# A change to a kernel

A Trainium2 kernel in Tile. Each change is traced through the code before it is run; then its result is given, and at the end why.

## The inputs

From the reference program:

~~~python
kernel_name = 'mk_adj_preln_d4_adj_256_d86bb6'
~~~

The reference program's inputs, by name, type and shape:

~~~text
x: float32 [128, 64, 256]
adj: float32 [64, 64]
L0_gnn_W1: float32 [512, 256]
L0_gnn_b1: float32 [512]
L0_gnn_g1: float32 [512]
L0_gnn_be1: float32 [512]
L0_gnn_W2: float32 [256, 512]
L0_gnn_b2: float32 [256]
L0_gnn_g2: float32 [256]
L0_gnn_be2: float32 [256]
L1_gnn_Wg0: float32 [256, 256]
L1_gnn_bg0: float32 [256]
L1_gnn_Wg1: float32 [256, 256]
L1_gnn_bg1: float32 [256]
L1_gnn_Wih: float32 [4, 1024, 256]
L1_gnn_Whh: float32 [4, 1024, 256]
L1_gnn_bih: float32 [4, 1024]
L1_gnn_bhh: float32 [4, 1024]
L2_gnn_Wqkv: float32 [256, 768]
L2_gnn_Wo: float32 [256, 256]
L3_gnn_W: float32 [256, 768]
~~~

## The kernel

This version passes the check below.

~~~python
from contextlib import ExitStack
import concourse.bass as bass
import concourse.tile as tile
from concourse import mybir
from concourse.masks import make_identity
from concourse._compat import with_exitstack
F32 = mybir.dt.float32
AF = mybir.ActivationFunctionType
OP = mybir.AluOpType
AX = mybir.AxisListType
P = 128
EPS = 1e-5
NEG = -1e30
@with_exitstack
def kernel_body(
    ctx: ExitStack,
    tc: tile.TileContext,
    x: bass.AP,
    adj: bass.AP,
    adj_t: bass.AP,
    w1t: bass.AP,
    w2t: bass.AP,
    bn1: bass.AP,
    bn2: bass.AP,
    wg0: bass.AP,
    wg1: bass.AP,
    bg0: bass.AP,
    bg1: bass.AP,
    wih_t: bass.AP,
    whh_t: bass.AP,
    bih: bass.AP,
    bhh: bass.AP,
    wqkv: bass.AP,
    wo: bass.AP,
    w3: bass.AP,
    out: bass.AP,
):
    nc = tc.nc
    B, T, D = x.shape
    H0 = w1t.shape[1]
    KD = D // P
    KH = H0 // P
    G = 4 * D
    KG = G // P
    SKIP = wih_t.shape[0]
    HEADS = 4
    HD = D // HEADS
    CH = 512
    NJ = CH // P
    NB = CH // T
    NCH = B * T // CH
    SUP = 2
    assert 2 * T == P and D == 2 * P and HD * 2 == P and NCH % SUP == 0
    xr = x.rearrange("b t d -> (b t) d").rearrange("(c j p) d -> c p j d", j=NJ, p=P)
    outr = out.rearrange("b t d -> (b t) d").rearrange("(c j p) d -> c p j d", j=NJ, p=P)
    const = ctx.enter_context(tc.tile_pool(name="const", bufs=1))
    res = ctx.enter_context(tc.tile_pool(name="res", bufs=1))
    psum = ctx.enter_context(tc.tile_pool(name="psum", bufs=8, space=bass.MemoryType.PSUM))
    small = ctx.enter_context(tc.tile_pool(name="small", bufs=4))
    def pool(name, bufs, side="left"):
        stack = ExitStack()
        return stack.enter_context(tc.tile_pool(name=name, bufs=bufs, side=side,
                                                reuse_waits="tile")), stack.close
    def bank(name):
        return psum.tile([P, CH], F32, tag="ps", name=name)
    ident = const.tile([P, P], F32, name="ident")
    make_identity(nc, ident)
    mhalf = const.tile([P, 8], F32, name="mhalf")
    nc.vector.memset(mhalf, -0.5)
    def rsqrt(dst, src, eps):
        nc.gpsimd.tensor_scalar(dst, src, eps, None, op0=OP.add)
        nc.gpsimd.tensor_tensor(dst, dst, mhalf[:, : dst.shape[1]], OP.pow)
    adj_bd = const.tile([P, P], F32, name="adj_bd")
    adjt_bd = const.tile([P, P], F32, name="adjt_bd")
    nc.vector.memset(adj_bd, 0.0)
    nc.vector.memset(adjt_bd, 0.0)
    ahat_t = const.tile([P, P], F32, name="ahat_t")
    mask2 = const.tile([P, T], F32, name="mask2")
    mask3 = const.tile([P, 2 * T], F32, name="mask3")
    bn1_sb = const.tile([P, 3, KH], F32, name="bn1_sb")
    bn2_sb = const.tile([P, 3, KD], F32, name="bn2_sb")
    def degrees(setup):
        an = setup.tile([P, P], F32, name="an")
        ant = setup.tile([P, P], F32, name="ant")
        nc.vector.tensor_add(an, adj_bd, ident)
        nc.vector.tensor_add(ant, adjt_bd, ident)
        deg = setup.tile([P, 4], F32, name="deg")
        dg = setup.tile([P, P], F32, name="dg")
        nc.vector.tensor_mul(dg, an, ident)
        nc.vector.tensor_reduce(deg[:, 0:1], ant, AX.X, OP.add)
        nc.vector.tensor_reduce(deg[:, 1:2], an, AX.X, OP.add)
        nc.vector.tensor_reduce(deg[:, 2:3], dg, AX.X, OP.add)
        nc.vector.tensor_add(deg[:, 3:4], deg[:, 0:1], deg[:, 1:2])
        nc.vector.tensor_sub(deg[:, 3:4], deg[:, 3:4], deg[:, 2:3])
        dinv = setup.tile([P, 1], F32, name="dinv")
        rsqrt(dinv, deg[:, 3:4], 0.0)
        return an, dinv
    def normalized(setup, an, dinv):
        rows = setup.tile([P, P], F32, name="rows")
        nc.vector.tensor_scalar(rows, an, dinv, None, op0=OP.mult)
        pt = bank("pt_ahat")
        nc.tensor.transpose(pt[:, :P], rows, ident)
        nc.vector.tensor_scalar(ahat_t, pt[:, :P], dinv, None, op0=OP.mult)
    def masks(setup):
        causal = setup.tile([P, P], F32, name="causal")
        nc.gpsimd.affine_select(
            out=causal, in_=adj_bd, pattern=[[-1, P]], compare_op=OP.is_ge, fill=NEG, base=0,
            channel_multiplier=1,
        )
        for e in range(2):
            r = slice(e * T, (e + 1) * T)
            nc.vector.tensor_copy(mask2[r, :], causal[r, r])
            for i in range(2):
                nc.vector.tensor_scalar(mask3[r, i * T : (i + 1) * T], adj_bd[r, r], 0.0, NEG,
                                        op0=OP.is_equal, op1=OP.mult)
    def keep_busy(n, name):
        ps = bank(f"idle_{name}")
        for i in range(n):
            nc.tensor.transpose(ps[:, :P], ident, ident)
    def ln_stats(src, name):
        st = small.tile([P, NJ, 6], F32, tag="ln_st", name=f"st_{name}")
        mv = small.tile([P, NJ, 2], F32, tag="ln_mv", name=f"mv_{name}")
        for j in range(NJ):
            nc.vector.bn_stats(st[:, j, :], src[:, j, :])
            nc.vector.bn_aggr(mv[:, j, :], st[:, j, :])
        rstd = small.tile([P, NJ], F32, tag="ln_rstd", name=f"rstd_{name}")
        rsqrt(rstd, mv[:, :, 1], EPS)
        return mv, rstd
    def ln_apply(dst, src, mv, rstd, name):
        nmr = small.tile([P, NJ], F32, tag="ln_nmr", name=f"nmr_{name}")
        nc.vector.scalar_tensor_tensor(nmr, mv[:, :, 0], -1.0, rstd, op0=OP.mult, op1=OP.mult)
        for j in range(NJ):
            nc.scalar.activation(dst[:, j, :], src[:, j, :], AF.Relu, bias=nmr[:, j : j + 1],
                                 scale=rstd[:, j : j + 1])
    def layernorm_relu(dst, src, name):
        ln_apply(dst, src, *ln_stats(src, name), name)
    def half(r):
        return slice(r * T, (r + 1) * T)
    def aggregate(src, mat, name):
        banks = [bank(f"agg{e}_{name}").rearrange("p (k j t) -> p k j t", j=NJ, t=T) for e in range(2)]
        for j in range(NJ):
            for k in range(KD):
                for i in range(2):
                    for e in range(2):
                        f = slice(k * P + i * T, k * P + (i + 1) * T)
                        nc.tensor.matmul(banks[e][half(i), k, j, :], src[half(e), j, f],
                                         mat[half(e), half(e)], start=True, stop=True)
        return [ps.rearrange("p k j t -> p (k j) t") for ps in banks]
    def to_channels(dst, src, name):
        for k in range(KD):
            ps = bank(f"tc{k}_{name}")
            pv = ps.rearrange("p (t e r n) -> p t r e n", t=NJ // 2, e=2, r=2)
            for j in range(NJ):
                nc.tensor.transpose(pv[:, j // 2, j % 2], src[:, j, k * P : (k + 1) * P], ident)
            if k % 2 == 0:
                nc.vector.tensor_copy(dst[:, k, :], ps)
            else:
                nc.scalar.copy(dst[:, k, :], ps)
    def to_tokens(src, name):
        banks = [bank(f"at{h}_{name}") for h in range(NJ // 2)]
        for j in range(NJ):
            for k in range(KD):
                f = j % 2 * D + k * P
                nc.tensor.transpose(banks[j // 2][:, f : f + P], src(k, j), ident)
        return banks
    Q = P // 32
    dram = ctx.enter_context(tc.tile_pool(name="dram", bufs=4, space=bass.MemoryType.DRAM))
    def put(mid, name):
        far = dram.tile([P, Q, CH * KD // Q], F32, tag="far", name=f"far_{name}")
        nc.sync.dma_start(far, mid)
        return far
    def get(dst, far):
        src = far.rearrange("(a t) b n -> b t a n", a=Q)
        for b in range(Q):
            nc.sync.dma_start(dst[b * 32 : (b + 1) * 32], src[b])
    def add_squares(dst, base, src):
        for h in range(2):
            q = slice(h * Q // 2, (h + 1) * Q // 2)
            def part(a):
                return a.rearrange("p j (k q c) -> p q (j k) c", k=KD, q=Q)[:, q]
            nc.vector.tensor_add(part(dst), part(base), src[:, q].rearrange("p q (n c) -> p q n c", c=32))
    def bn_params(stats, bn, pool, name):
        n = stats.shape[1]
        mv = pool.tile([P, n, 2], F32, name=f"mv_{name}")
        sc = pool.tile([P, n], F32, name=f"sc_{name}")
        sh = pool.tile([P, n], F32, name=f"sh_{name}")
        for m in range(n):
            one = slice(m, m + 1)
            nc.vector.bn_aggr(mv[:, m, :], stats[:, m, :, :].rearrange("p c s -> p (c s)"))
            rsqrt(sc[:, one], mv[:, m, 1:2], EPS)
            nc.vector.tensor_mul(sc[:, one], sc[:, one], bn[:, 1, one])
            nc.vector.tensor_mul(sh[:, one], mv[:, m, 0:1], sc[:, one])
            nc.vector.tensor_sub(sh[:, one], bn[:, 2, one], sh[:, one])
        return sc, sh
    st2 = const.tile([P, KD, NCH, 6], F32, name="st2")
    z2 = {}
    wqk_sb = const.tile([P, KD, D], F32, name="wqk_sb")
    wvo_sb = const.tile([P, KD, D], F32, name="wvo_sb")
    nc1 = const.tile([P, KD, P], F32, name="nc1")
    c2 = const.tile([P, D], F32, name="c2")
    z1b, close_z1b = pool("z1b", 1)
    w0, close_w0 = pool("w0", 1)
    l0, close_l0 = pool("l0", 2)
    setup, close_setup = pool("setup", 1, "right")
    w1_sb = w0.tile([P, KD, H0], F32, name="w1_sb")
    st1 = w0.tile([P, KH, NCH, 6], F32, name="st1")
    z1, hs, aggs = {}, {}, {}
    def load0(c):
        xt = l0.tile([P, NJ, D], F32, tag="xt", name=f"xt_{c}", bufs=3)
        nc.sync.dma_start(xt, xr[c])
        hs[c] = l0.tile([P, NJ, D], F32, tag="h", name=f"h_{c}")
        return xt
    def norm0(c):
        xt = load0(c)
        layernorm_relu(hs[c], xt, f"a{c}")
    def aggregate0(c):
        aggs[c] = l0.tile([P, KD, CH], F32, tag="agg", name=f"agg_{c}")
        dst = aggs[c].rearrange("p k (j e t) -> p e (k j) t", e=2, t=T)
        for e, ps in enumerate(aggregate(hs.pop(c), ahat_t, f"a{c}")):
            if e == 0:
                nc.vector.tensor_copy(dst[:, e], ps)
            else:
                nc.scalar.copy(dst[:, e], ps)
    def product1(c):
        agg = aggs.pop(c)
        lo = res.tile([P, KD, CH], F32, tag=f"r{c}", name=f"z1a_{c}")
        hi = z1b.tile([P, KH - KD, CH], F32, tag=f"z{c}", name=f"z1b_{c}")
        z1[c] = [lo[:, m, :] for m in range(KD)] + [hi[:, m, :] for m in range(KH - KD)]
        for m in range(KH):
            if c == 0 and 2 * m == KH:
                aggregate0(1)
                ln_apply(hs[2], *stats2, "a2")
            ps = bank(f"z1_{c}_{m}")
            for k in range(KD):
                nc.tensor.matmul(ps, w1_sb[:, k, m * P : (m + 1) * P], agg[:, k, :],
                                 start=(k == 0), stop=(k == KD - 1))
            nc.scalar.activation(z1[c][m], ps, AF.Identity, bias=bn1_sb[:, 0, m : m + 1])
            nc.vector.bn_stats(st1[:, m, c, :], z1[c][m])
        z2[c] = lo
    def product2(chunks, by_block):
        h1 = {c: l0b.tile([P, KH, CH], F32, tag="h1", name=f"h1_{c}") for c in chunks}
        banks = {(c, m): bank(f"z2_{c}_{m}") for c in chunks for m in range(KD)}
        for k in range(KH):
            for c in chunks:
                nc.scalar.activation(h1[c][:, k, :], z1[c][k], AF.Relu, bias=sh1[:, k : k + 1],
                                     scale=sc1[:, k : k + 1])
        order = [(c, m, k) for c in chunks for m in range(KD) for k in range(KH)]
        for c, m, k in sorted(order, key=lambda o: o[2]) if by_block else order:
            nc.tensor.matmul(banks[c, m], w2_sb[:, k, m * P : (m + 1) * P], h1[c][:, k, :],
                             start=(k == 0), stop=(k == KH - 1))
        for c in chunks:
            for m in range(KD):
                nc.vector.tensor_scalar(z2[c][:, m, :], banks[c, m], bn2_sb[:, 0, m : m + 1], None,
                                        op0=OP.add)
                nc.vector.bn_stats(st2[:, m, c, :], z2[c][:, m, :])
    with tc.manual_schedule(engines={mybir.EngineType.PE, mybir.EngineType.DVE,
                                     mybir.EngineType.Activation, mybir.EngineType.Pool,
                                     mybir.EngineType.SP}):
        for e in range(2):
            r = slice(e * T, (e + 1) * T)
            nc.sync.dma_start(adj_bd[r, r], adj)
            nc.scalar.dma_start(adjt_bd[r, r], adj_t)
        xts = [l0.tile([P, NJ, D], F32, tag="xt", name=f"xt_{c}", bufs=3) for c in range(2)]
        nc.sync.dma_start(xts[0][:, : NJ // 2], xr[0][:, : NJ // 2])
        nc.scalar.dma_start(xts[0][:, NJ // 2 :], xr[0][:, NJ // 2 :])
        nc.gpsimd.dma_start(w1_sb, w1t.rearrange("(k p) f -> p k f", p=P))
        nc.sync.dma_start(xts[1], xr[1])
        for c in range(2):
            hs[c] = l0.tile([P, NJ, D], F32, tag="h", name=f"h_{c}")
        nc.sync.dma_start(bn1_sb, bn1)
        an, dinv = degrees(setup)
        keep_busy(20, "a")
        mv, rstd = ln_stats(xts[0], "a0")
        normalized(setup, an, dinv)
        keep_busy(16, "b")
        ln_apply(hs[0], xts[0], mv, rstd, "a0")
        mv, rstd = ln_stats(xts[1], "a1")
        aggregate0(0)
        ln_apply(hs[1], xts[1], mv, rstd, "a1")
        keep_busy(8, "c")
        xt = load0(2)
        stats2 = xt, *ln_stats(xt, "a2")
        product1(0)
    tc.no_sync_barrier()
    with tc.manual_schedule(engines={mybir.EngineType.PE}):
        nc.gpsimd.dma_start(bn2_sb, bn2)
        masks(setup)
        close_setup()
        l0b, close_l0b = pool("l0b", 2, "right")
        w2_sb = l0b.tile([P, KH, D], F32, name="w2_sb", bufs=1)
        nc.gpsimd.dma_start(w2_sb, w2t.rearrange("(k p) f -> p k f", p=P))
        for c in range(1, NCH):
            if c + 1 < NCH:
                aggregate0(c + 1)
            if c + 2 < NCH:
                norm0(c + 2)
            product1(c)
        sc1, sh1 = bn_params(st1, bn1_sb, w0, "bn1")
        product2([0, 1], True)
        close_l0()
        stage, close_stage = pool("stage", 1)
        wqkv_sb = stage.tile([P, KD, 3 * D], F32, name="wqkv_sb")
        wo_sb = stage.tile([P, KD, D], F32, name="wo_sb")
        bg0_sb = stage.tile([P, D], F32, name="bg0_sb")
        bg1_sb = stage.tile([P, D], F32, name="bg1_sb")
        wg1_st = stage.tile([P, KD, D], F32, name="wg1_st")
        nc.sync.dma_start(wqkv_sb, wqkv.rearrange("(k p) f -> p k f", p=P))
        nc.sync.dma_start(wo_sb, wo.rearrange("(k p) f -> p k f", p=P))
        nc.sync.dma_start(bg0_sb, bg0.partition_broadcast(P))
        nc.sync.dma_start(bg1_sb, bg1.partition_broadcast(P))
        nc.sync.dma_start(wg1_st, wg1.rearrange("(k p) f -> p k f", p=P))
        wt = stage.tile([P, 3 * KD, D], F32, name="wt")
        c1 = stage.tile([P, KD, P], F32, name="c1")
        def weight_transposes():
            for f in range(3 * KD):
                ps = bank(f"wt_{f}")
                for k in range(KD):
                    nc.tensor.transpose(ps[:, k * P : (k + 1) * P],
                                        wqkv_sb[:, k, f * P : (f + 1) * P], ident)
                nc.vector.tensor_copy(wt[:, f, :], ps[:, :D])
        def weight_products():
            for m in range(KD):
                ps = bank(f"c1_{m}")
                nc.tensor.matmul(ps[:, :P], bg0_sb[:, m * P : (m + 1) * P], adjt_bd, start=True,
                                 stop=True)
                nc.scalar.copy(c1[:, m, :], ps[:, :P])
                nc.scalar.mul(nc1[:, m, :], ps[:, :P], -1.0)
            for a in range(KD):
                for dst, lhs, rhs in ((wqk_sb, 0, wt[:, KD : 2 * KD, :]), (wvo_sb, 2 * KD, wo_sb)):
                    ps = bank(f"wp_{a}_{lhs}")
                    for f in range(KD):
                        nc.tensor.matmul(ps[:, :D], wt[:, lhs + f, a * P : (a + 1) * P],
                                         rhs[:, f, :], start=(f == 0), stop=(f == KD - 1))
                    nc.scalar.copy(dst[:, a, :], ps[:, :D])
            ps = bank("c2")
            for k in range(KD):
                nc.tensor.matmul(ps[:, :D], c1[:, k, :], wg1_st[:, k, :], start=(k == 0),
                                 stop=(k == KD - 1))
            nc.vector.tensor_add(c2, ps[:, :D], bg1_sb)
        for c in range(2, NCH):
            product2([c], False)
        weight_transposes()
        sc2, sh2 = bn_params(st2, bn2_sb, const, "bn2")
        weight_products()
    close_stage()
    close_w0()
    close_z1b()
    close_l0b()
    xs = {}
    w1, close_w1 = pool("w1", 1)
    l1, close_l1 = pool("l1", 2)
    l1r, close_l1r = pool("l1r", 2, "right")
    wg0_sb = w1.tile([P, KD, D], F32, name="wg0_sb")
    wg1_sb = w1.tile([P, KD, D], F32, name="wg1_sb")
    nc.sync.dma_start(wg0_sb, wg0.rearrange("(k p) f -> p k f", p=P))
    nc.sync.dma_start(wg1_sb, wg1.rearrange("(k p) f -> p k f", p=P))
    bias = const.tile([P, SKIP, KG], F32, name="bias")
    bias2 = const.tile([P, SKIP, KG], F32, name="bias2")
    nc.sync.dma_start(bias, bih)
    nc.sync.dma_start(bias2, bhh)
    nc.vector.tensor_add(bias, bias, bias2)
    wih_sb, whh_sb = [], []
    for p in range(SKIP):
        wih_sb.append(w1.tile([P, KD, G], F32, name=f"wih_{p}"))
        whh_sb.append(w1.tile([P, KD, G], F32, name=f"whh_{p}") if p else None)
    def load_windows(p):
        nc.gpsimd.dma_start(wih_sb[p], wih_t[p].rearrange("(k p) f -> p k f", p=P))
        if p:
            nc.gpsimd.dma_start(whh_sb[p], whh_t[p].rearrange("(k p) f -> p k f", p=P))
    load_windows(0)
    load_windows(1)
    hTs = {}
    def convolutions(c):
        xt = l1.tile([P, NJ, D], F32, tag="xt", name=f"xt1_{c}", bufs=2)
        nc.sync.dma_start(xt, xr[c])
        y = l1r.tile([P, KD, CH], F32, tag="g", name=f"y_{c}", bufs=3)
        for m in range(KD):
            nc.vector.tensor_scalar(y[:, m, :], z2[c][:, m, :], sc2[:, m : m + 1],
                                    sh2[:, m : m + 1], op0=OP.mult, op1=OP.add)
        if c < SUP:
            banks = to_tokens(lambda k, j: y[:, k, j * P : (j + 1) * P], f"b{c}")
        else:
            mid = res.tile([P, Q, CH * KD // Q], F32, tag=f"r{c}", name=f"ym_{c}")
            for k in range(KD):
                nc.vector.transpose(
                    mid.rearrange("p b (j k c) -> p k j b c", j=NJ, k=KD)[:, k],
                    y[:, k, :].rearrange("p (j b t) -> p j b t", b=Q, t=32))
            far = put(mid, f"y{c}")
            dst = y.rearrange("p k (q n) -> p (k q) n", q=2)
            get(dst, far)
        yield
        xs[c] = res.tile([P, NJ, D], F32, tag=f"r{c}", name=f"xs_{c}")
        if c < SUP:
            for h, ps in enumerate(banks):
                t = slice(2 * h, 2 * h + 2)
                nc.vector.tensor_add(xs[c][:, t, :], xt[:, t, :],
                                     ps.rearrange("p (j d) -> p j d", d=D))
        else:
            add_squares(xs[c], xt, dst)
        stats = ln_stats(xs[c], f"b{c}")
        yield
        h = l1r.tile([P, NJ, D], F32, tag="g", name=f"h1_{c}", bufs=3)
        ln_apply(h, xs[c], *stats, f"b{c}")
        yield
        agg = l1r.tile([P, KD, CH], F32, tag="g", name=f"agg1_{c}", bufs=3)
        for e, ps in enumerate(aggregate(h, adjt_bd, f"b{c}")):
            nc.vector.tensor_copy(
                agg.rearrange("p k (j e t) -> p e (k j) t", e=2, t=T)[:, e], ps)
        yield
        v = l1r.tile([P, KD, CH], F32, tag="g", name=f"v1_{c}", bufs=3)
        for m in range(KD):
            ps = bank(f"v1_{c}_{m}")
            for k in range(KD):
                nc.tensor.matmul(ps, wg0_sb[:, k, m * P : (m + 1) * P], agg[:, k, :],
                                 start=(k == 0), stop=(k == KD - 1))
            nc.vector.tensor_tensor(v[:, m, :].rearrange("p (j n) -> p j n", n=P),
                                    ps.rearrange("p (j n) -> p j n", n=P),
                                    nc1[:, m, None, :].to_broadcast([P, NJ, P]), OP.max)
        yield
        u = l1r.tile([P, NJ, D], F32, tag="g", name=f"u1_{c}", bufs=3)
        for t in range(NJ // 2):
            ps = bank(f"u1_{c}_{t}").rearrange("p (j d) -> p j d", d=D)
            for i in range(2):
                j = 2 * t + i
                for k in range(KD):
                    nc.tensor.matmul(ps[:, i, :], v[:, k, j * P : (j + 1) * P], wg1_sb[:, k, :],
                                     start=(k == 0), stop=(k == KD - 1))
            nc.vector.tensor_add(u[:, 2 * t : 2 * t + 2, :], ps,
                                 c2[:, None, :].to_broadcast([P, 2, D]))
        yield
        hT = hTs[c // SUP][:, :, c % SUP * CH : (c % SUP + 1) * CH]
        for e, ps in enumerate(aggregate(u, adjt_bd, f"c{c}")):
            nc.scalar.activation(hT.rearrange("p k (n e) -> p e k n", e=2)[:, e],
                                 ps.rearrange("p (k j) t -> p k (j t)", k=KD), AF.Relu)
        yield
    def lstm(p, hT, nb, name):
        nw = T // p
        n = nb * nw
        hv = hT.rearrange("p k (j t e) -> p k j t e", t=T, e=2)
        wi, wh, bs = wih_sb[p - 1], whh_sb[p - 1], bias[:, p - 1, :]
        cell = [None] * KD
        hs = None
        for s in range(p):
            cols = slice(s, s + (nw - 1) * p + 1, p)
            last = s == p - 1
            hn = None if last else l1.tile([P, KD, CH], F32, tag="hs", name=f"hs_{name}_{s}")
            gates = (0, 1, 2, 3) if s else (0, 2, 3)
            done = []
            for c in range(KD):
                banks = {q: bank(f"g{q}_{name}_{s}_{c}") for q in gates}
                for q in gates:
                    o = slice((q * KD + c) * P, (q * KD + c + 1) * P)
                    for k in range(KD):
                        nc.tensor.matmul(
                            banks[q][:, :n].rearrange("p (j w e) -> p j w e", w=nw, e=2),
                            wi[:, k, o], hv[:, k, :, cols, :],
                            start=(k == 0), stop=(not s and k == KD - 1))
                for q in gates:
                    o = slice((q * KD + c) * P, (q * KD + c + 1) * P)
                    for k in range(KD if s else 0):
                        nc.tensor.matmul(banks[q][:, :n], wh[:, k, o], hs[:, k, :n],
                                         start=False, stop=(k == KD - 1))
                g = {}
                for q in gates:
                    t = l1.tile([P, CH], F32, tag=f"gate{q}", name=f"gate{q}_{name}_{s}_{c}")
                    g[q] = t[:, :n]
                    nc.scalar.activation(g[q], banks[q][:, :n], AF.Tanh if q == 2 else AF.Sigmoid,
                                         bias=bs[:, q * KD + c : q * KD + c + 1])
                if s:
                    nc.vector.tensor_mul(g[0], g[0], g[2])
                    nc.vector.tensor_mul(cell[c], cell[c], g[1])
                    nc.vector.tensor_add(cell[c], cell[c], g[0])
                else:
                    t = l1.tile([P, CH], F32, tag=f"cell{c}", name=f"cell{c}_{name}")
                    cell[c] = t[:, :n]
                    nc.vector.tensor_mul(cell[c], g[0], g[2])
                nc.scalar.activation(g[2], cell[c], AF.Tanh)
                done.append((g[3], g[2]))
                if not last:
                    nc.vector.tensor_mul(hn[:, c, :n], g[3], g[2])
                if not (last and c == KD - 1):
                    yield
            if last:
                for c, (o, t) in enumerate(done):
                    nc.vector.tensor_mul(hv[:, c, :, cols, :],
                                         o.rearrange("p (j w e) -> p j w e", w=nw, e=2),
                                         t.rearrange("p (j w e) -> p j w e", w=nw, e=2))
            hs = hn
        yield
    def residual(c, hT):
        i = c % SUP
        mid = l1r.tile([P, Q, CH * KD // Q], F32, tag="g", name=f"hm_{c}", bufs=3)
        for k in range(KD):
            for e in range(2):
                nc.vector.transpose(
                    mid.rearrange("p (e h) (j k c) -> p k e j h c", e=2, j=NJ, k=KD)[:, k, e],
                    hT[:, k, i * CH : (i + 1) * CH].rearrange("p (j h t e) -> p e j h t", e=2,
                                                              h=Q // 2, t=32)[:, e])
        far = put(mid, f"h{c}")
        yield
        dst = hT[:, i, :].rearrange("p (q n) -> p q n", q=Q)
        get(dst, far)
        yield
        add_squares(xs[c], xs[c], dst)
        yield
    def lstms(sc, hT):
        for p in range(1, SKIP + 1):
            per = NB * min(p, SUP)
            for i in range(SUP * NB // per):
                yield from lstm(p, hT[:, :, i * per * T : (i + 1) * per * T], per, f"{sc}_{p}_{i}")
    def new_hT(sc):
        hTs[sc] = l1r.tile([P, KD, SUP * CH], F32, tag="hT", name=f"hT_{sc}")
    st, steps = {}, {}
    def step(f):
        steps[f.__name__] = f
    def norm(c, l):
        st[c, "n" + l] = ln_stats(xs[c], f"n{l}_{c}")
    def apply(c, l, h):
        st[c, "h" + l] = h
        ln_apply(h, xs[c], *st.pop((c, "n" + l)), f"n{l}_{c}")
    def transposes(c, l, hT):
        st[c, "hT" + l] = hT
        to_channels(hT, st.pop((c, "h" + l)), f"n{l}_{c}")
    def early(c):
        norm(c, "2")
        yield
        apply(c, "2", l1r.tile([P, NJ, D], F32, tag="g", name=f"h2_{c}", bufs=3))
        yield
        if not c:
            new_hT(NCH // SUP)
        transposes(c, "2", hTs[NCH // SUP][:, :, c * CH : (c + 1) * CH])
        yield
    RESIDUAL = (0, 0, 0, 0, 3, 5)
    CONV = (1, 2, 3, 5, 7, 8), (7, 10, 11, 12, 13, 14, 15)
    AHEAD = 17
    FIRST = (0, 2, 4, 5, 6, 7, 8)
    EARLY = (1, 2, 7), (8, 9, 13)
    START = (0, 1, 0, 0, 1, 0, 1, 0, 1, 0, 1, 0, 1)
    with tc.manual_schedule(engines={mybir.EngineType.PE, mybir.EngineType.DVE, mybir.EngineType.Pool,
                                     mybir.EngineType.SP}):
        new_hT(0)
        convs = {c: convolutions(c) for c in range(NCH)}
        for n, i in enumerate(START):
            if n == 2:
                keep_busy(4, "d")
            if n == 5:
                keep_busy(30, "e")
            next(convs[i])
        load_windows(2)
        load_windows(3)
        last = NCH // SUP - 1
        for sc in range(last + 1):
            todo = {}
            def units(places, unit):
                for n in places:
                    todo.setdefault(n, []).append(unit)
            if sc:
                rs = [residual((sc - 1) * SUP + i, hTs[sc - 1]) for i in range(SUP)]
                for n, u in zip(RESIDUAL, rs * 3):
                    units([n], u)
            else:
                units([0], convs[1])
            if sc < last:
                units(CONV[0] if sc else FIRST, convs[(sc + 1) * SUP])
                units(CONV[1], convs[(sc + 1) * SUP + 1])
                new_hT(sc + 1)
            else:
                for i in range(SUP):
                    units(EARLY[i], early(i))
            if sc + 1 < last:
                units([AHEAD], convs[(sc + 2) * SUP])
            for n, _ in enumerate(lstms(sc, hTs[sc])):
                for u in todo.pop(n, ()):
                    next(u)
            assert not todo
    close_l1()
    close_w1()
    w2p, close_w2 = pool("w2", 1)
    l2, close_l2 = pool("l2", 2)
    w3_sb = w2p.tile([P, KD, 3 * D], F32, name="w3_sb")
    nc.sync.dma_start(w3_sb, w3.rearrange("(k p) f -> p k f", p=P))
    def project_v(dst, hT, w, first, name):
        for t in range(NJ // 2):
            ps = bank(f"v_{name}_{t}").rearrange("p (j d) -> p j d", d=D)
            for i in range(2):
                j = 2 * t + i
                for k in range(KD):
                    nc.tensor.matmul(ps[:, i, :], hT[:, k, j * P : (j + 1) * P],
                                     w[:, k, first : first + D], start=(k == 0),
                                     stop=(k == KD - 1))
            nc.scalar.copy(dst[:, 2 * t : 2 * t + 2, :], ps)
    def project_t(m, hT, w, name):
        ps = bank(f"p{m}_{name}")
        for k in range(KD):
            nc.tensor.matmul(ps, w[:, k, m * P : (m + 1) * P], hT[:, k, :],
                             start=(k == 0), stop=(k == KD - 1))
        return ps
    def shifted(s, n, name):
        mx = small.tile([P, n], F32, tag=f"mx{n}", name=f"mx_{name}")
        nc.vector.tensor_reduce(mx, s, AX.X, OP.max)
        nc.gpsimd.tensor_tensor(s, s, mx[:, :, None].to_broadcast([P, n, T]), OP.subtract)
    def sums(s, n, name):
        sm = small.tile([P, n], F32, tag=f"sm{n}", name=f"sm_{name}")
        nc.vector.tensor_reduce(sm, s, AX.X, OP.add)
        return sm
    def divided(s, sm, n, name):
        rs = small.tile([P, n], F32, tag=f"rs{n}", name=f"rs_{name}")
        nc.vector.reciprocal(rs, sm)
        nc.vector.tensor_mul(s, s, rs[:, :, None].to_broadcast([P, n, T]))
    def transposed(dst, src, n, name):
        for b in range(0, n, NJ):
            w = min(n - b, NJ)
            ps = bank(f"tr_{name}_{b}")
            for i in range(w):
                nc.tensor.transpose(
                    ps[:, i * P : (i + 1) * P],
                    src[:, 2 * (b + i) : 2 * (b + i) + 2, :].rearrange("p r t -> p (r t)"), ident)
            d = dst[:, b : b + w, :].rearrange("p j n -> p (j n)")
            if b == 0:
                nc.scalar.copy(d, ps[:, : w * P])
            else:
                nc.vector.tensor_copy(d, ps[:, : w * P])
    def columns(j, e):
        b = (j // 2 * 2 + e) * 2 + j % 2
        return slice(b * T, (b + 1) * T)
    def pairs(a, r):
        return a.rearrange("p (t r) d -> p r t d", r=2)[:, r]
    for l in "23":
        steps["norm" + l] = lambda c, l=l: norm(c, l)
        steps["apply" + l] = lambda c, l=l: apply(
            c, l, l2.tile([P, NJ, D], F32, tag="h", name=f"h{l}_{c}"))
        steps["chan" + l] = lambda c, l=l: transposes(
            c, l, l2.tile([P, KD, CH], F32, tag="hT", name=f"hT{l}_{c}"))
    @step
    def q2(c):
        st[c, "q2"] = q = l2.tile([P, KD, CH], F32, tag="q", name=f"q2_{c}")
        hT = st[c, "hT2"]
        nc.scalar.copy(q[:, 0, :], project_t(0, hT, wqk_sb, f"q2_{c}"))
        st[c, "q2b"] = project_t(1, hT, wqk_sb, f"q2_{c}")
    @step
    def copyq2(c):
        nc.vector.tensor_copy(st[c, "q2"][:, 1, :], st.pop((c, "q2b")))
    @step
    def v2(c):
        st[c, "v2"] = v = l2.tile([P, NJ, D], F32, tag="v", name=f"v2_{c}")
        project_v(v, st[c, "hT2"], wvo_sb, 0, f"2_{c}")
    @step
    def score2(c):
        q, hT = st.pop((c, "q2")), st.pop((c, "hT2"))
        ps = bank(f"s2_{c}")[:, : NJ * T].rearrange("p (j t) -> p j t", t=T)
        for j in range(NJ):
            for e in range(2):
                for k in range(KD):
                    nc.tensor.matmul(ps[half(e), j, :], q[:, k, columns(j, e)],
                                     hT[:, k, columns(j, e)], start=(k == 0), stop=(k == KD - 1))
        st[c, "s2"] = s = l2.tile([P, NJ, T], F32, tag="s2", name=f"s2_{c}")
        nc.vector.scalar_tensor_tensor(s, ps, float(D) ** -0.5,
                                       mask2[:, None, :].to_broadcast([P, NJ, T]),
                                       op0=OP.mult, op1=OP.add)
        shifted(s, NJ, f"2_{c}")
    @step
    def exp2(c):
        nc.scalar.activation(st[c, "s2"], st[c, "s2"], AF.Exp)
    @step
    def divide2(c):
        s = st[c, "s2"]
        divided(s, sums(s, NJ, f"2_{c}"), NJ, f"2_{c}")
    @step
    def turn2(c):
        st[c, "att2"] = att = l2.tile([P, NJ // 2, P], F32, tag="att2", name=f"att2_{c}")
        transposed(att, st.pop((c, "s2")), NJ // 2, f"2_{c}")
    @step
    def out2(c):
        att, v = st.pop((c, "att2")), st.pop((c, "v2"))
        ps = [bank(f"o2_{c}_{r}").rearrange("p (t d) -> p t d", d=D) for r in range(2)]
        for t in range(NJ // 2):
            for e in range(2):
                for r in range(2):
                    nc.tensor.matmul(ps[r][half(e), t, :], att[half(r), t, half(e)],
                                     v[half(r), 2 * t + e, :], start=True, stop=True)
        for r in range(2):
            nc.vector.tensor_add(pairs(xs[c], r), pairs(xs[c], r), ps[r])
    def qk3(c, m):
        if m == 0:
            st[c, "q3"] = l2.tile([P, KD, CH], F32, tag="q", name=f"q3_{c}")
            st[c, "k3"] = l2.tile([P, KD, CH], F32, tag="k", name=f"k3_{c}")
        hT = st[c, "hT3"]
        nc.scalar.copy(st[c, "q3"][:, m, :], project_t(m, hT, w3_sb, f"q3_{c}"))
        nc.vector.tensor_copy(st[c, "k3"][:, m, :], project_t(KD + m, hT, w3_sb, f"k3_{c}"))
    for m in range(KD):
        steps[f"qk{m}"] = lambda c, m=m: qk3(c, m)
    def scores(c):
        q, kk = st.pop((c, "q3")), st.pop((c, "k3"))
        st[c, "s3"] = s = l2.tile([P, NJ * HEADS, T], F32, tag="s3", name=f"s3_{c}")
        sv = s.rearrange("p (t m r j) k -> p r (t m) (j k)", m=KD, r=2, j=2)
        ps = [bank(f"s3_{c}_{r}").rearrange("p (t m j k) -> p t m j k", m=KD, j=2, k=T)
              for r in range(2)]
        for m in range(KD):
            for j in range(NJ):
                for e in range(2):
                    for r in range(2):
                        nc.tensor.matmul(ps[r][half(e), j // 2, m, j % 2, :],
                                         q[half(r), m, columns(j, e)],
                                         kk[half(r), m, columns(j, e)], start=True, stop=True)
        return s, sv, [p.rearrange("p t m j k -> p (t m) (j k)") for p in ps]
    def masked(sv, ps):
        nc.vector.scalar_tensor_tensor(sv, ps, float(HD) ** -0.5,
                                       mask3[:, None, :].to_broadcast([P, ps.shape[1], 2 * T]),
                                       op0=OP.mult, op1=OP.add)
    @step
    def score3(c):
        s, sv, ps = scores(c)
        for r in range(2):
            masked(sv[:, r], ps[r])
        shifted(s, NJ * HEADS, f"3_{c}")
    @step
    def v3(c):
        st[c, "v3"] = v = l2.tile([P, NJ, D], F32, tag="v", name=f"v3_{c}")
        project_v(v, st.pop((c, "hT3")), w3_sb, 2 * D, f"3_{c}")
    @step
    def exp3(c):
        nc.scalar.activation(st[c, "s3"], st[c, "s3"], AF.Exp)
    @step
    def sum3(c):
        st[c, "sm3"] = sums(st[c, "s3"], NJ * HEADS, f"3_{c}")
    @step
    def divide3(c):
        divided(st[c, "s3"], st.pop((c, "sm3")), NJ * HEADS, f"3_{c}")
    @step
    def turn3(c):
        st[c, "att3"] = att = l2.tile([P, NJ // 2 * HEADS, P], F32, tag="att3", name=f"att3_{c}")
        transposed(att, st.pop((c, "s3")), NJ // 2 * HEADS, f"3_{c}")
    def products3(ps, att, v, t):
        for hd in range(HEADS):
            f = slice(hd * HD, (hd + 1) * HD)
            for e in range(2):
                for r in range(2):
                    nc.tensor.matmul(ps[r][half(e), f], att[half(r), t * HEADS + hd, half(e)],
                                     v[half(r), 2 * t + e, f], start=True, stop=True)
    @step
    def out3(c):
        att, v = st.pop((c, "att3")), st.pop((c, "v3"))
        ps = [bank(f"o3_{c}_{r}").rearrange("p (t d) -> p t d", d=D) for r in range(2)]
        for t in range(NJ // 2):
            products3([p[:, t, :] for p in ps], att, v, t)
        st[c, "o3"] = ps
    @step
    def store(c):
        o = l2.tile([P, NJ, D], F32, tag="o", name=f"o_{c}")
        for r, ps in enumerate(st.pop((c, "o3"))):
            nc.vector.tensor_add(pairs(o, r), pairs(xs[c], r), ps)
        nc.sync.dma_start(outr[c], o)
    @step
    def table(c):
        nc.scalar.activation(small.tile([P, 1], F32, tag="table", name="table"),
                             hTs[last][:, 0, :1], AF.Exp)
    ends = {NCH - SUP + i: residual(NCH - SUP + i, hTs[NCH // SUP - 1]) for i in range(SUP)}
    steps["res1"] = lambda c: next(ends[c])
    def halves(f):
        steps[f.__name__ + "a"] = lambda c: f(c, 0)
        steps[f.__name__ + "b"] = lambda c: f(c, 1)
    N3 = NJ * HEADS // 2
    @step
    def score3h(c):
        st[c, "s3all"], sv, ps = scores(c)
        for t in range(2):
            for r in range(2):
                masked(sv[:, r, t * KD : (t + 1) * KD], ps[r][:, t * KD : (t + 1) * KD])
            shifted(st[c, "s3all"][:, t * N3 : (t + 1) * N3, :], N3, f"3{t}_{c}")
    @halves
    def exp3(c, t):
        s = st[c, "s3", t] = st[c, "s3all"][:, t * N3 : (t + 1) * N3, :]
        nc.scalar.activation(s, s, AF.Exp)
    @halves
    def sum3(c, t):
        st[c, "sm3", t] = sums(st[c, "s3", t], N3, f"3{t}_{c}")
    @halves
    def divide3(c, t):
        divided(st[c, "s3", t], st[c, "sm3", t], N3, f"3{t}_{c}")
    @halves
    def turn3(c, t):
        if not t:
            st[c, "att3"] = l2.tile([P, NJ // 2 * HEADS, P], F32, tag="att3", name=f"att3_{c}")
        ps = bank(f"tr_3{t}_{c}")
        for i in range(HEADS):
            nc.tensor.transpose(ps[:, i * P : (i + 1) * P],
                                st[c, "s3", t][:, 2 * i : 2 * i + 2, :].rearrange("p r t -> p (r t)"),
                                ident)
        d = st[c, "att3"][:, t * HEADS : (t + 1) * HEADS, :].rearrange("p j n -> p (j n)")
        if t:
            nc.vector.tensor_copy(d, ps)
        else:
            nc.scalar.copy(d, ps)
    @halves
    def out3(c, t):
        att, v = st[c, "att3"], st[c, "v3"]
        st[c, "o3", t] = [bank(f"o3_{c}_{t}_{r}")[:, :D] for r in range(2)]
        products3(st[c, "o3", t], att, v, t)
    @halves
    def store(c, t):
        if not t:
            st[c, "o"] = l2.tile([P, NJ, D], F32, tag="o", name=f"o_{c}")
        o = st[c, "o"]
        for r in range(2):
            nc.vector.tensor_add(o[:, 2 * t + r, :], xs[c][:, 2 * t + r, :], st[c, "o3", t][r])
        nc.sync.dma_start(outr[c][:, 2 * t : 2 * t + 2], o[:, 2 * t : 2 * t + 2])
    ROUND = """exp3-2 q2+0 sum3-2 apply3-1 divide3-2 copyq2+0 v2+0 norm2+1 score2+0 turn3-2 chan3-1 exp2+0
               out3-2 store-2 divide2+0 qk0-1 apply2+1 qk1-1 turn2+0 chan2+1 out2+0 score3-1 norm3+0 v3-1"""
    FIRST = """table+0 q2+0 norm2+2 copyq2+0 apply2+2 res1+14 res1+15 v2+0 score2+0 res1+14 res1+15
               exp2+0 q2+1 divide2+0 copyq2+1 chan2+2 turn2+0 v2+1 res1+14 res1+15 out2+0 score2+1
               norm3+0 exp2+1 q2+2 divide2+1 copyq2+2 apply3+0 v2+2 norm2+3 turn2+1 score2+2 chan3+0
               out2+1 exp2+2 qk0+0 divide2+2 turn2+2 norm3+1 qk1+0 apply3+1 out2+2 score3+0 apply2+3
               chan3+1 chan2+3 exp3+0 v3+0 sum3+0 divide3+0 norm3+2 qk0+1 turn3+0 qk1+1 out3+0 store+0
               score3+1 v3+1"""
    LAST = """q2+0 copyq2+0 exp3-2 sum3-2 v2+0 apply3-1 divide3-2 score2+0 v3-2 exp2+0 divide2+0
              turn3-2 turn2+0 chan3-1 out2+0 out3-2 norm3+0 store-2 qk0-1 apply3+0 qk1-1 chan3+0
              score3-1 qk0+0 exp3-1 sum3-1 divide3-1 qk1+0 score3h+0 v3-1 exp3a+0 exp3b+0 sum3a+0
              turn3-1 out3-1 divide3a+0 sum3b+0 divide3b+0 store-1 v3+0 turn3a+0 turn3b+0 out3a+0
              storea+0 out3b+0 storeb+0"""
    assert (NCH, SUP) == (16, 2)
    def run(order, c):
        for name in order.split():
            i = max(name.find("+"), name.find("-"))
            steps[name[:i]](c + int(name[i:]))
    with tc.manual_schedule(engines={mybir.EngineType.PE, mybir.EngineType.DVE,
                                     mybir.EngineType.Activation, mybir.EngineType.Pool}):
        run(FIRST, 0)
        for c in range(3, NCH - 2):
            run(ROUND, c)
        run(ROUND.removesuffix("v3-1"), NCH - 2)
        run(LAST, NCH - 1)
    close_l2()
    close_w2()
    close_l1r()
def kernel(**inputs):
    import numpy as np
    import concourse.bacc as bacc
    from concourse.bass_utils import run_bass_kernel_spmd
    a = {k: np.asarray(v) for k, v in inputs.items()}
    def columns(*vectors):
        return np.stack([v.reshape(-1, P) for v in vectors]).transpose(2, 0, 1)
    device = {
        "x": a["x"],
        "adj": a["adj"],
        "adj_t": a["adj"].T,
        "w1t": a["L0_gnn_W1"].T,
        "w2t": a["L0_gnn_W2"].T,
        "bn1": columns(a["L0_gnn_b1"], a["L0_gnn_g1"], a["L0_gnn_be1"]),
        "bn2": columns(a["L0_gnn_b2"], a["L0_gnn_g2"], a["L0_gnn_be2"]),
        "wg0": a["L1_gnn_Wg0"],
        "wg1": a["L1_gnn_Wg1"],
        "bg0": a["L1_gnn_bg0"],
        "bg1": a["L1_gnn_bg1"],
        "wih_t": a["L1_gnn_Wih"].transpose(0, 2, 1),
        "whh_t": a["L1_gnn_Whh"].transpose(0, 2, 1),
        "bih": columns(*a["L1_gnn_bih"]),
        "bhh": columns(*a["L1_gnn_bhh"]),
        "wqkv": a["L2_gnn_Wqkv"],
        "wo": a["L2_gnn_Wo"],
        "w3": a["L3_gnn_W"],
    }
    nc = bacc.Bacc("TRN2", target_bir_lowering=False, num_devices=1)
    arrays, args = {}, []
    for name, v in device.items():
        v = np.ascontiguousarray(v)
        arrays[f"in_{name}_dram"] = v
        args.append(nc.dram_tensor(f"in_{name}_dram", v.shape, mybir.dt.from_np(v.dtype),
                                   kind="ExternalInput").ap())
    args.append(nc.dram_tensor("out_dram", a["x"].shape, F32, kind="ExternalOutput").ap())
    with tile.TileContext(nc) as tc:
        kernel_body(tc, *args)
    r = run_bass_kernel_spmd(nc, [arrays], core_ids=[0])
    return r.results[0]["out_dram"]
~~~

## The check

Each version is built for the chip and then run in the instruction-level simulator with its race detector on. The run must end, and the outputs must be finite and agree with the reference within bounds. A version can fail by a data race, a semaphore race, a deadlock, NaN or inf, wrong values, a read of memory that it has not written, or a refusal by the build. The simulator fills memory that was never written with NaN and refuses most reads of bytes that still belong to an earlier tile. Tile gives a tile its slot at its first write; tiles of one tag take their slots in the order in which the code first writes them, while other ready work may be reordered; a deadlock over slots is found when the kernel is built.

## Change 1, to the kernel above

~~~diff
--- before.py
+++ after.py
@@ -146,8 +146,8 @@
                         nc.tensor.matmul(banks[e][half(i), k, j, :], src[half(e), j, f],
                                          mat[half(e), half(e)], start=True, stop=True)
         return [ps.rearrange("p k j t -> p (k j) t") for ps in banks]
-    def to_channels(dst, src, name):
-        for k in range(KD):
+    def to_channels(dst, src, name, blocks=range(KD)):
+        for k in blocks:
             ps = bank(f"tc{k}_{name}")
             pv = ps.rearrange("p (t e r n) -> p t r e n", t=NJ // 2, e=2, r=2)
             for j in range(NJ):
@@ -338,8 +338,9 @@
                                  stop=(k == KD - 1))
             nc.vector.tensor_add(c2, ps[:, :D], bg1_sb)
         for c in range(2, NCH):
+            if c == NCH - 2:
+                weight_transposes()
             product2([c], False)
-        weight_transposes()
         sc2, sh2 = bn_params(st2, bn2_sb, const, "bn2")
         weight_products()
     close_stage()
@@ -397,6 +398,7 @@
                                      ps.rearrange("p (j d) -> p j d", d=D))
         else:
             add_squares(xs[c], xt, dst)
+        yield
         stats = ln_stats(xs[c], f"b{c}")
         yield
         h = l1r.tile([P, NJ, D], F32, tag="g", name=f"h1_{c}", bufs=3)
@@ -404,8 +406,11 @@
         yield
         agg = l1r.tile([P, KD, CH], F32, tag="g", name=f"agg1_{c}", bufs=3)
         for e, ps in enumerate(aggregate(h, adjt_bd, f"b{c}")):
-            nc.vector.tensor_copy(
-                agg.rearrange("p k (j e t) -> p e (k j) t", e=2, t=T)[:, e], ps)
+            d = agg.rearrange("p k (j e t) -> p e (k j) t", e=2, t=T)[:, e]
+            if c < SUP and e:
+                nc.scalar.copy(d, ps)
+            else:
+                nc.vector.tensor_copy(d, ps)
         yield
         v = l1r.tile([P, KD, CH], F32, tag="g", name=f"v1_{c}", bufs=3)
         for m in range(KD):
@@ -518,9 +523,9 @@
     def apply(c, l, h):
         st[c, "h" + l] = h
         ln_apply(h, xs[c], *st.pop((c, "n" + l)), f"n{l}_{c}")
-    def transposes(c, l, hT):
+    def transposes(c, l, hT, blocks=range(KD)):
         st[c, "hT" + l] = hT
-        to_channels(hT, st.pop((c, "h" + l)), f"n{l}_{c}")
+        to_channels(hT, st[c, "h" + l], f"n{l}_{c}", blocks)
     def early(c):
         norm(c, "2")
         yield
@@ -528,23 +533,24 @@
         yield
         if not c:
             new_hT(NCH // SUP)
-        transposes(c, "2", hTs[NCH // SUP][:, :, c * CH : (c + 1) * CH])
-        yield
+        for k in range(KD):
+            transposes(c, "2", hTs[NCH // SUP][:, :, c * CH : (c + 1) * CH], [k])
+            yield
     RESIDUAL = (0, 0, 0, 0, 3, 5)
-    CONV = (1, 2, 3, 5, 7, 8), (7, 10, 11, 12, 13, 14, 15)
+    CONV = (1, 1, 2, 3, 5, 7, 8), (7, 10, 10, 11, 12, 13, 14, 15)
     AHEAD = 17
-    FIRST = (0, 2, 4, 5, 6, 7, 8)
-    EARLY = (1, 2, 7), (8, 9, 13)
-    START = (0, 1, 0, 0, 1, 0, 1, 0, 1, 0, 1, 0, 1)
+    FIRST = (0, 2, 2, 4, 5, 6, 7, 8)
+    EARLY = (1, 2, 3, 3), (4, 5, 7, 13)
+    START = (0, 1, 0, 0, 1, 0, 1, 0, 1, 0, 1, 0, 1, 0, 1)
     with tc.manual_schedule(engines={mybir.EngineType.PE, mybir.EngineType.DVE, mybir.EngineType.Pool,
                                      mybir.EngineType.SP}):
         new_hT(0)
         convs = {c: convolutions(c) for c in range(NCH)}
         for n, i in enumerate(START):
-            if n == 2:
-                keep_busy(4, "d")
-            if n == 5:
-                keep_busy(30, "e")
+            if n == 7:
+                keep_busy(30, "d")
+            if n == 8:
+                keep_busy(6, "e")
             next(convs[i])
         load_windows(2)
         load_windows(3)
~~~

### Trace

1. The hunks, in order.
 - `to_channels` gains `blocks`, so one call may do only some k. It touches "ps" banks and `dst[:, k, :]`.
 - `weight_transposes()` moves ahead of `product2([14], False)`. It touches `wt`, `wqkv_sb` and six "ps" banks.
 - `convolutions` gains a `yield` between the residual add and `ln_stats`.
 - In `convolutions`, for c < 2, the second aggregate copy goes to the Scalar engine.
 - `transposes` gains `blocks` and reads `st[c, "h" + l]` without popping it.
 - `early` yields once per k block.
 - CONV, FIRST, EARLY and START are rewritten, and `keep_busy` is moved and resized. RESIDUAL is unchanged. These places decide when tags "g" and "hT" of `l1r` are first written.

2. `to_channels` defaults. With `blocks=range(KD)` the loop is k = 0, 1 as before, so the calls through `steps["chan2"]` and `steps["chan3"]` are the same. With `[0]` the copy is `nc.vector.tensor_copy`; with `[1]` it is `nc.scalar.copy`. Two calls cover both halves of `dst`, and none is left unwritten.

3. `weight_transposes` earlier. Does it read anything not yet loaded? `wqkv_sb` is loaded by the SP DMA written before the function is defined, and Tile orders the read after it. `wt[:, f, :]` is still written before `weight_products`. The six banks come one at a time from eight slots, and each is freed by its own DVE copy. At that point `product2([13])` holds two banks that DVE drains, and nothing in that drain needs a later PE instruction. The PE order is only pinned earlier for 12 transposes, and all their inputs are DMA results. Closed by `nc.vector.tensor_copy(wt[:, f, :], ps[:, :D])`.

4. Number of yields. `convolutions` now has: y, add, stats, h, agg, v, u, hT, making eight.
 - START names 0 at positions 0, 2, 3, 5, 7, 9, 11, 13: eight. It names 1 at positions 1, 4, 6, 8, 10, 12, 14: seven, and `units([0], convs[1])` adds the eighth.
 - FIRST has eight, for chunk 2.
 - `CONV[0]` has seven and AHEAD adds one. `CONV[1]` has eight.
 - `early` yields norm, apply, k=0, k=1: four, and both EARLY tuples have four.

 No generator is exhausted and none is left short.

5. The Scalar copy for c < 2. `ps` is PSUM and `d` is SBUF fp32; the Trainium skill's PSUM page lets ScalarE read PSUM. The two copies write different e columns of `agg`, from different banks. `v1` reads both through Tile's dependencies. Legal.

6. START and tag "g" with three slots. First writes run y0, y1, h0 (position 5), agg0 (7), h1 (8), v0 (9), agg1 (10), u0 (11), v1 (12), u1 (14). agg0 wants y0's slot, whose last reader is `to_tokens` at position 0. h1 wants y1's slot, read at position 1. v0 wants h0's slot, read by the aggregate at 7. All these readers come earlier in program order. The `keep_busy` bank at 7 joins banks that have earlier readers: chunk 0's token banks are read at position 2 and chunk 1's at 4. It needs no later instruction.

7. Middle super-chunks, for example sc = 3. Chunk A runs AHEAD at 17 of the previous one, then 1, 1, 2, 3, 5, 7, 8. Its "g" writes, h at 2, agg at 3, v at 5 and u at 7, fall where they fell before, because the added yield is absorbed by the doubled 1. Chunk B has y at 7 and add and stats both at 10. Its `hT` write for sc+1 is at 8 for A and 15 for B. The residual of sc-1 finishes at 3 and 5, so slot reuse of "hT" at 8 comes after 5. Here the new `hT` is first written after unit 5.

8. The last super-chunk, sc = 7. `rs` holds residual(12, hTs[6]) and residual(13, hTs[6]). `zip(RESIDUAL, rs * 3)` pairs (0, r12), (0, r13), (0, r12), (0, r13), (3, r12), (5, r13). So the third step of residual(13), `add_squares(xs[c], xs[c], dst)`, is emitted at n = 5. Its `dst` is `hT[:, i, :]` with i = 1, a view of hTs[6] that `get(dst, far)` filled at n = 0. hTs[6] therefore has a DVE reader at n = 5.

9. When is hTs[8] first written? `early(0)` is placed at `(1, 2, 3, 3)`: norm at 1, apply at 2, and at the first 3 it runs `new_hT(NCH // SUP)`, that is hTs[8], then `transposes(..., [0])`. That call ends in `nc.vector.tensor_copy(dst[:, k, :], ps)`, a DVE write into hTs[8]. Before the change the unit was at 7, after 5. Now it is at 3, before 5.

10. Which slot does it get? `new_hT` uses `l1r.tile(..., tag="hT")` with no `bufs` override, and `l1r` is `pool("l1r", 2, "right")`: two slots. hTs[7] holds one; it is read and written by the LSTM of this very super-chunk until its end, and by the residuals in `ends` later. The other is hTs[6]'s. Could a third slot exist? No: the list of "hT" tiles in this pool is hTs[0] to hTs[8], two at a time. The "hT" tag of `l2` belongs to another pool.

11. Can DVE do the n = 5 add first? The block is `tc.manual_schedule` with DVE in `engines`, so DVE keeps the code's order: the copy into hTs[8] at n = 3, then `add_squares` of chunk 13 at n = 5. The copy waits for hTs[6] to be released. The release depends on every accessor of hTs[6], the n = 5 add among them. That add stands behind the copy on the same engine. The cycle is closed and no other engine can break it. Is the first write perhaps the Scalar copy of k = 1, which is not pinned? It is emitted after the DVE copy in the code, and tiles are needed by both, so the pinned DVE copy remains blocked until release either way.

12. Remaining places. `early(1)` at 4, 5, 7, 13 writes the second half of hTs[8] and adds no slot. Tag "g" at sc = 7: hm_12 and hm_13 at 0, h2_0 at 2, h2_1 at 5; the hm tiles are read by `put` at 0, so slots come free from earlier instructions. `transposes` not popping `st` only keeps a Python reference, which gives Tile no access.

13. Weighing. The only fault found is the "hT" slot cycle of steps 8 to 11. It is certain on every schedule because both instructions are pinned on DVE, and a slot deadlock is found when the kernel is built, before any value exists. The forecast is that the build reports a deadlock where hTs[8] waits for hTs[6].

Verdict before the run: it deadlocks (chance of passing: 4 in 100).

### Result

The version deadlocked.

~~~text
DeadlockException: Deadlock detected!
Tile hT_8_8530 (needed by I-8542, InstTensorCopy from kernel.py::158) is waiting for a slot of tag 'hT' of pool 'l1r' (bufs=2); all of that tag's slots are held by hT_6_6658, hT_7_7541.
If the tiles on a line above must be live at the same time, raise bufs= for their tag or give some of them another tag.
  line 876, in kernel: with tile.TileContext(nc) as tc:
~~~

## Trying a fix

Steps 8 to 11 found this fault: in the message, hT_8_8530, needed by I-8542, is hTs[8], and hT_6_6658 and hT_7_7541 hold both slots. Only the `3, 3` in `EARLY` sets it off; the repair places that first write after unit 5.

~~~diff
--- before.py
+++ after.py
@@ -541,5 +541,5 @@
     AHEAD = 17
     FIRST = (0, 2, 2, 4, 5, 6, 7, 8)
-    EARLY = (1, 2, 3, 3), (4, 5, 7, 13)
+    EARLY = (1, 2, 6, 6), (4, 5, 7, 13)
     START = (0, 1, 0, 0, 1, 0, 1, 0, 1, 0, 1, 0, 1, 0, 1)
     with tc.manual_schedule(engines={mybir.EngineType.PE, mybir.EngineType.DVE, mybir.EngineType.Pool,
~~~

At 6, the copy into hTs[8] follows the add of chunk 13 on DVE, so hTs[6] can be released first. Both tuples keep four entries, and `early(1)` still finds hTs[8] created at 7. In tag "g", h2_1 at 5 now precedes the transposes of h2_0, but it can take the slot of hm_12, which `put` read at 0. A fault hidden behind the build error remains the main risk; the other slot orders recount cleanly. Chance of passing: 90 in 100.

The patched version passed the check.

The pass confirms that the patched build orders both `hT` tiles and that no second fault lay behind the deadlock under this check; the version was not run on a chip. The patch cures the fault. It moves chunk 0's transposes from 3 to 6, still ahead of the 7 before the change, and keeps the other hunks. Unit 5 is another place, untested: `RESIDUAL` units are listed before `EARLY` ones there. So for this slot the write has to follow only the add in unit 5; "after unit 5", as the try and step 7 put it, is stricter than needed if it means the whole unit.

## Why change 1 failed

The deciding rule: on an engine in program order, the first write of a tile must come after that engine's last use of the tile whose slot it takes. It follows from Tile's slot reuse and the DVE entry of `manual_schedule`. Before the change, `EARLY = (1, 2, 7), (8, 9, 13)` kept to this rule: the first write came at 7, after the last residual unit at 5.

On a chip. The build stops while the instructions are being ordered, so no program exists and nothing reaches a chip.

The trace in hindsight. The forecast was right, and steps 8 to 11, which decided it, hold.

Step 3 is false in one clause, "all their inputs are DMA results": the transposes also read `ident`, which `make_identity` builds at the start of the kernel. Its conclusion stands, since `ident` is written long before.

The patched version passed with the moved `weight_transposes()`, the START places and the Scalar copy in it, so none of these brought a fault under this check.

To carry over. When a change moves the first write of a rotating tile earlier on a manually ordered engine, find the uses of the tile whose slot it takes. Check that those on that engine are emitted earlier, and that those on other engines wait for nothing emitted on it after the write.
